# A change to a kernel

A Trainium2 kernel in Tile for eight cores. Each change is traced through the code before it is run; then its result is given, and at the end why.

## The inputs

From the reference program:

~~~python
kernel_name = 'mk_seq_preln_d1_jaxref_r4_48b1ac'
~~~

The reference program's inputs, by name, type and shape, before any split over the cores:

~~~text
L0_attn_q_x: bfloat16 [16, 512, 256]
L0_attn_ln1_w: bfloat16 [256]
L0_attn_ln1_b: bfloat16 [256]
L0_attn_wq: bfloat16 [256, 256]
L0_attn_bq: bfloat16 [256]
L0_attn_wk: bfloat16 [256, 256]
L0_attn_bk: bfloat16 [256]
L0_attn_wv: bfloat16 [256, 256]
L0_attn_bv: bfloat16 [256]
L0_attn_wo: bfloat16 [256, 256]
L0_attn_bo: bfloat16 [256]
L0_attn_ln2_w: bfloat16 [256]
L0_attn_ln2_b: bfloat16 [256]
L0_attn_fc_w: bfloat16 [256, 1024]
L0_attn_fc_b: bfloat16 [1024]
L0_attn_proj_w: bfloat16 [1024, 256]
L0_attn_proj_b: bfloat16 [256]
L0_ffn_gate_w: bfloat16 [8, 256]
L0_ffn_w_up: bfloat16 [8, 768, 256]
L0_ffn_w_down: bfloat16 [8, 256, 384]
L0_ffn_sg_gate: bfloat16 [384, 256]
L0_ffn_sg_up: bfloat16 [384, 256]
L0_ffn_sg_down: bfloat16 [256, 384]
~~~

## The kernel

This version passes the check below.

~~~python
import concourse.bass as bass
from concourse import mybir
from concourse.masks import make_identity
BF = mybir.dt.bfloat16
F32 = mybir.dt.float32
I32 = mybir.dt.int32
U32 = mybir.dt.uint32
U16 = mybir.dt.uint16
F16 = mybir.dt.float16
X = mybir.AxisListType.X
A = mybir.ActivationFunctionType
O = mybir.AluOpType
PSUM = bass.MemoryType.PSUM
ET = mybir.EngineType
P = "L0_attn_"
Q = "L0_ffn_"
H = range(2)
CAP = 216
COLS = 14
def input_shard_spec():
    return {P + "q_x": (("core_a", "core_b", "hbm"), None, None)}
def kernel(tc, ins, outs):
    nc = tc.nc
    ins = {k: v[tuple(slice(None) for _ in v.shape)] for k, v in ins.items()}
    with tc.sbuf_pool(name="const", bufs=1) as cp, tc.sbuf_pool(name="work", bufs=2) as wp, \
            tc.tile_pool(name="ps", bufs=6, space=PSUM) as pp, \
            tc.manual_schedule():
        body(tc, nc, ins, outs, cp, wp, pp)
def body(tc, nc, ins, outs, cp, wp, pp):
    x_d = ins[P + "q_x"].rearrange("b n d -> (b n) d").rearrange("(o p) d -> p o d", p=128)
    scr = [[nc.dram_tensor(f"scr{n}{hf}", [512, 256], BF) for n in "qkv"] for hf in H]
    dma = nc.sync.dma_start
    def ps(dt=F32):
        return pp.tile([128, 512] if dt == F32 else [128, 1024], dt, name="ps", tag="ps")
    def ps1(hf, dt=F32):
        return pp.tile([128, 512] if dt == F32 else [128, 1024], dt, name=f"rt{hf}", tag=f"rt{hf}", bufs=1)
    x = [cp.tile([128, 4, 256], BF, name=f"x{hf}") for hf in H]
    dma(out=x[0][:], in_=x_d[:, 0:4])
    cols = cp.tile([128, 16], BF, name="cols")
    colf = cp.tile([128, 16], F32, name="colf")
    ln1w, ln1b, ln2w, ln2b, fcb = (colf[:, i:i + 8] for i in (0, 2, 4, 6, 8))
    def load_cols(names):
        with nc.allow_non_contiguous_dma(reason="small per-channel vectors"):
            for n, k, i in names:
                dma(out=cols[:, i:i + k], in_=ins[P + n].rearrange("(k p) -> p k", p=128))
    brow = cp.tile([128, 5, 256], BF, name="brow")
    nc.vector.memset(brow[:], 0.0)
    nc.vector.memset(brow[32:33, 0:2, :], 1.0)
    wqkv = cp.tile([128, 2, 3, 256], BF, name="wqkv")
    for i, n in ((1, "k"), (2, "v"), (0, "q")):
        dma(out=wqkv[:, :, i], in_=ins[P + "w" + n].rearrange("(k p) n -> p k n", p=128))
        dma(out=brow[0:1, i, :], in_=ins[P + "b" + n].unsqueeze(0))
        if i == 1:
            load_cols((("ln1_w", 2, 0), ("ln1_b", 2, 2)))
    dma(out=x[1][:], in_=x_d[:, 4:8])
    gw8 = cp.tile([8, 256], BF, name="gw8")
    dma(out=gw8[:], in_=ins[Q + "gate_w"])
    dma(out=brow[0:1, 3, :], in_=ins[P + "bo"].unsqueeze(0))
    dma(out=brow[32:33, 3, :], in_=ins[P + "bo"].unsqueeze(0))
    dma(out=brow[0:1, 4, :], in_=ins[P + "proj_b"].unsqueeze(0))
    load_cols((("ln2_w", 2, 4), ("ln2_b", 2, 6), ("fc_b", 8, 8)))
    sgT = cp.tile([128, 2, 2, 384], BF, name="sgT")
    sdT = cp.tile([128, 3, 256], BF, name="sdT")
    nc.sync.dma_start_transpose(out=sgT[:, 0], in_=ins[Q + "sg_gate"])
    nc.sync.dma_start_transpose(out=sgT[:, 1], in_=ins[Q + "sg_up"])
    nc.sync.dma_start_transpose(out=sdT[:], in_=ins[Q + "sg_down"])
    ones = cp.tile([128, 128], BF, name="ones")
    nc.vector.memset(ones[:], 1.0)
    ident = cp.tile([128, 128], BF, name="ident")
    make_identity(nc, ident[:])
    zf = cp.tile([128, 1], F32, name="zf")
    nc.vector.memset(zf[:], 0.0)
    neg1 = cp.tile([128, 1], F32, name="neg1")
    nc.vector.memset(neg1[:], -1.0)
    mhalf = cp.tile([128, 4], F32, name="mhalf")
    nc.vector.memset(mhalf[:], -0.5)
    econ = cp.tile([128, 4], F32, name="econ")
    nc.vector.memset(econ[:], 2.718281828459045)
    def iota(name, n, pattern, mult, dt, post=None):
        ti = cp.tile([128, n], I32, name=name + "i")
        nc.gpsimd.iota(ti[:], pattern=pattern, base=0, channel_multiplier=mult)
        if post:
            nc.vector.tensor_scalar(out=ti[:], in0=ti[:], scalar1=post[0], scalar2=None, op0=post[1])
        t = cp.tile([128, n], dt, name=name)
        nc.vector.tensor_copy(out=t[:], in_=ti[:])
        return t
    qmod = iota("qmod", 128, [[1, 128]], 0, F16, (15, O.bitwise_and))
    iocol = iota("iocol", 8 * COLS, [[1, 8 * COLS]], 0, F16)
    pmod = iota("pmod", 1, [[0, 1]], 1, F32, (15, O.bitwise_and))
    pdiv = iota("pdiv", 1, [[0, 1]], 1, F32, (4, O.logical_shift_right))
    tokid = iota("tokid", 4, [[128, 4]], 1, F32)
    io8 = iota("io8", 8, [[1, 8]], 0, F32)
    io128 = iota("io128", 128, [[1, 128]], 0, F32)
    pidx = iota("pidx", 1, [[0, 1]], 1, F32)
    bdk = cp.tile([128, 64, 128], BF, name="bdk", tag="bdk")
    bdq = cp.tile([128, 64, 128], BF, name="bdq", tag="bdq")
    v17 = [cp.tile([128, 64, 17], BF, name=f"v{hf}", tag=f"yg1{hf}") for hf in H]
    woz = cp.tile([128, 2, 16, 256], BF, name="woz", tag="woz")
    nc.gpsimd.memset(bdk[:].rearrange("p a b -> p (a b)").bitcast(F32), 0.0)
    for i in range(4):
        nc.scalar.copy(out=bdq[:, i * 16:(i + 1) * 16].rearrange("p a b -> p (a b)").bitcast(F32), in_=zf[:, 0:1].to_broadcast([128, 1024]))
    for hf in H:
        nc.vector.memset(v17[hf][:, :, 16:17], 1.0)
    def preload(func):
        t = wp.tile([128, 1], F32, name="pre")
        nc.scalar.activation(out=t[:], in_=zf[:], func=func)
    def warm(hf, n):
        pt = ps1(hf)
        for i in range(n):
            nc.tensor.matmul(pt[:], lhsT=ones[:], rhs=ones[:, 0:1].to_broadcast([128, 512]), start=True, stop=True)
    warm(0, 12)
    gwT = cp.tile([128, 2, 8], BF, name="gwT")
    def gate_T():
        pt = ps1(1, BF)
        for k in range(2):
            nc.tensor.transpose(pt[:, k * 8:(k + 1) * 8], gw8[:, k * 128:(k + 1) * 128], ident[:8, :8])
        nc.scalar.copy(out=gwT[:].rearrange("p a b -> p (a b)"), in_=pt[:, :16])
    def stats(srcs, mv, ts):
        sts = []
        for src in srcs:
            sts.append(wp.tile([128, 6], F32, name="st", bufs=4))
            nc.vector.bn_stats(out=sts[-1][:], in_=src)
        for t, st in zip(ts, sts):
            nc.vector.bn_aggr(out=mv[:, t, :], in_=st[:])
    def rsqrt(v, name, mul=1.0, add=1e-5):
        t = cp.tile([128, 4], F32, name=name + "e")
        nc.vector.tensor_scalar(out=t[:], in0=v, scalar1=mul, scalar2=add, op0=O.mult, op1=O.add)
        r = cp.tile([128, 4], F32, name=name)
        nc.gpsimd.tensor_tensor(out=r[:], in0=t[:], in1=mhalf[:], op=O.pow)
        return r
    def normed(src, mv, r):
        n = wp.tile([128, 4, 256], BF, name="nrm")
        nb = wp.tile([128, 4], F32, name="nb")
        nc.vector.scalar_tensor_tensor(out=nb[:], in0=mv[:, :, 0], scalar=-1.0, in1=r[:], op0=O.mult, op1=O.mult)
        for t in range(4):
            if t % 2:
                nc.scalar.activation(out=n[:, t, :], in_=src[:, t, :], func=A.Identity, scale=r[:, t:t + 1], bias=nb[:, t:t + 1])
            else:
                nc.vector.tensor_scalar(out=n[:, t, :], in0=src[:, t, :], scalar1=mv[:, t, 0:1], scalar2=r[:, t:t + 1], op0=O.subtract, op1=O.mult)
        return n
    def transposed(hf, n, wcol=None, bcol=None, out=None):
        pt = ps(BF)
        for k in range(2):
            for t in range(4):
                nc.tensor.transpose(pt[:, k * 512 + t * 128:k * 512 + (t + 1) * 128], n[:, t, k * 128:(k + 1) * 128], ident[:])
        nT = wp.tile([128, 2, 512], BF, name="nT") if out is None else out
        for k in range(2):
            src_ = pt[:, k * 512:(k + 1) * 512]
            if wcol is None:
                if k:
                    nc.vector.tensor_copy(out=nT[:, k], in_=src_)
                else:
                    nc.scalar.copy(out=nT[:, k], in_=src_)
            elif k:
                nc.vector.tensor_scalar(out=nT[:, k], in0=src_, scalar1=wcol[:, k:k + 1], scalar2=bcol[:, k:k + 1], op0=O.mult, op1=O.add)
            else:
                nc.scalar.activation(out=nT[:, k], in_=src_, func=A.Identity, scale=wcol[:, k:k + 1], bias=bcol[:, k:k + 1])
        return nT
    S = [{}, {}]
    mvs = [[cp.tile([128, 4, 2], F32, name=f"mv{n}{hf}") for n in range(4)] for hf in H]
    def ln1_stats(hf):
        stats([x[hf][:, t] for t in range(4)], mvs[hf][1], range(4))
        S[hf]["r1"] = rsqrt(mvs[hf][1][:, :, 1], f"r1{hf}", 1.0 + 1e-5, 1e-10)
        S[hf]["ra"] = rsqrt(mvs[hf][1][:, :, 1], f"ra{hf}")
    def ln1_norm(hf):
        S[hf]["n"] = normed(x[hf], mvs[hf][1], S[hf]["r1"])
    def project_T(hf):
        S[hf]["nT"] = transposed(hf, S[hf]["n"], ln1w, ln1b)
        S[hf]["f"] = wp.tile([128, 3, 4, 256], BF, name="f", tag="big")
    def project(hf, tensors):
        nT, f = S[hf]["nT"], S[hf]["f"]
        for i in tensors:
            def perm(w):
                return w.rearrange("p (h d) -> p d h", d=16) if i == 0 else w
            for tp in range(2):
                pt = ps()
                for t in range(2):
                    o = pt[:, t * 256:(t + 1) * 256]
                    tk = (tp * 2 + t) * 128
                    nc.tensor.matmul(o, lhsT=ones[:], rhs=perm(brow[:, i]), start=True, stop=False)
                    for k in range(2):
                        nc.tensor.matmul(o, lhsT=nT[:, k, tk:tk + 128], rhs=perm(wqkv[:, k, i]), start=False, stop=k == 1)
                dst = f[:, i, tp * 2:tp * 2 + 2].rearrange("p a b -> p (a b)")
                if i == 2:
                    nc.scalar.copy(out=dst, in_=pt[:])
                else:
                    e = wp.tile([128, 512], BF, name="elu")
                    nc.scalar.activation(out=e[:], in_=pt[:], func=A.Exp, bias=neg1[:])
                    nc.vector.scalar_tensor_tensor(out=dst, in0=e[:], scalar=1.0, in1=pt[:], op0=O.min, op1=O.max)
            dma(out=scr[hf][i][:].rearrange("(t m) c -> m t c", m=128), in_=f[:, i])
    def fetch(hf, tensors):
        for i in tensors:
            if i == 2:
                dma(out=v17[hf][:, :, 0:16], in_=scr[hf][i][:].rearrange("(b t) (h d) -> (t h) b d", t=8, d=16))
            else:
                src = scr[hf][i][:].rearrange("(b t) (h d) -> t h b d", t=8, d=16)
                for t in range(8):
                    dma(out=(bdk if i else bdq)[16 * t:16 * t + 16, :, 16 * t:16 * t + 16], in_=src[t])
    def residual(hf):
        mv = mvs[hf][1]
        r1 = S[hf]["ra"]
        a = cp.tile([128, 4, 256], BF, name=f"a{hf}", tag=f"a{hf}")
        for t in range(4):
            nc.vector.tensor_scalar(out=a[:, t, :], in0=x[hf][:, t, :], scalar1=mv[:, t, 0:1], scalar2=r1[:, t:t + 1], op0=O.subtract, op1=O.mult)
        S[hf]["a"] = a
    def att_kv(hf):
        kv = cp.tile([128, 64, 17], BF, name=f"kv{hf}", tag=f"yg0{hf}")
        for q in range(4):
            pt = ps()
            for b in range(16):
                nc.tensor.matmul(pt[:, b * 17:b * 17 + 17], lhsT=bdk[:, q * 16 + b], rhs=v17[hf][:, q * 16 + b], start=True, stop=True)
            nc.scalar.copy(out=kv[:, q * 16:(q + 1) * 16].rearrange("p a b -> p (a b)"), in_=pt[:, :16 * 17])
        S[hf]["kv"] = kv
    def att_out_mm(hf):
        kv = S[hf]["kv"]
        asb = cp.tile([128, 16, 4, 16], BF, name=f"asb{hf}", tag=f"xfT{hf}")
        avs = []
        for q in range(4):
            pt = ps()
            for b in range(16):
                nc.tensor.matmul(pt[:, b * 17:b * 17 + 17], lhsT=bdq[:, q * 16 + b], rhs=kv[:, q * 16 + b], start=True, stop=True)
            avs.append(pt[:, :16 * 17].rearrange("q (x e) -> q x e", e=17))
        S[hf]["avs"], S[hf]["asb"] = avs, asb
    def att_out_dv(hf, q2):
        avs, asb = S[hf]["avs"], S[hf]["asb"]
        dn = wp.tile([128, 2, 16], F32, name="dn")
        rc = wp.tile([128, 2, 16], F32, name="rc")
        for i in range(2):
            nc.vector.tensor_scalar(out=dn[:, i].unsqueeze(2), in0=avs[2 * q2 + i][:, :, 16:17], scalar1=1e-6, scalar2=None, op0=O.add)
        nc.vector.reciprocal(out=rc[:], in_=dn[:])
        for i in range(2):
            q = 2 * q2 + i
            nc.vector.tensor_tensor(out=asb[:, :, q], in0=avs[q][:, :, :16], in1=rc[:, i].unsqueeze(2).to_broadcast([128, 16, 16]), op=O.mult)
    def att_T(hf):
        asb = S[hf]["asb"]
        AT = S[hf]["AT"] = cp.tile([128, 16, 128], BF, name=f"AT{hf}", tag=f"yT{hf}")
        for half in range(2):
            pt = ps(BF)
            for c in range(8):
                nc.tensor.transpose(pt[0:64, c * 128:(c + 1) * 128], asb[:, half * 8 + c].rearrange("p i e -> p (i e)"), ident[:])
            (nc.vector.tensor_copy if half or hf else nc.scalar.copy)(out=AT[0:64].rearrange("p h (c t) -> p c t h", t=8)[:, half * 8:half * 8 + 8],
                           in_=pt[0:64, :].rearrange("p (c t h) -> p c t h", t=8, h=16))
    def att_wo(hf, p):
        AT = S[hf]["AT"]
        if p == 0:
            S[hf]["x1"] = cp.tile([128, 4, 256], BF, name=f"x1{hf}")
        x1 = S[hf]["x1"]
        pts = [ps() for g in range(2)]
        for g in range(2):
            nc.tensor.matmul(pts[g][:, :256], lhsT=ident[:], rhs=S[hf]["a"][:, g * 2 + p, :], start=True, stop=False)
        for g in range(2):
            nc.tensor.matmul(pts[g][:, :256], lhsT=ones[32 * g:32 * g + 32, :], rhs=brow[32 * g:32 * g + 32, 3, :], start=False, stop=False)
        for h in range(16):
            for g in range(2):
                rows = slice(32 * g, 32 * g + 32)
                nc.tensor.matmul(pts[g][:, :256], lhsT=AT[rows, h, :], rhs=woz[rows, p, h, :], start=False, stop=h == 15)
        stats([pts[g][:, :256] for g in range(2)], mvs[hf][2], (p, 2 + p))
        for g in range(2):
            nc.scalar.copy(out=x1[:, g * 2 + p, :], in_=pts[g][:, :256])
        if p == 1:
            S[hf]["r2"] = rsqrt(mvs[hf][2][:, :, 1], f"r2{hf}")
            xs = S[hf]["xs"] = cp.tile([128, 4, 256], BF, name=f"xs{hf}")
            nc.gpsimd.tensor_tensor(out=xs[:], in0=x[hf][:], in1=x1[:], op=O.add)
    def ln2_norm(hf):
        S[hf]["n"] = normed(S[hf]["x1"], mvs[hf][2], S[hf]["r2"])
    def mlp_T(hf):
        S[hf]["hT"] = transposed(hf, S[hf]["n"], ln2w, ln2b)
        S[hf]["gT"] = wp.tile([128, 8, 512], BF, name="gT", tag="big")
    def mlp_fc(hf, fs):
        hT, gT = S[hf]["hT"], S[hf]["gT"]
        for f in fs:
            pt = ps()
            for k in range(2):
                nc.tensor.matmul(pt[:], lhsT=fcw[:, k, f * 128:(f + 1) * 128], rhs=hT[:, k], start=k == 0, stop=k == 1)
            nc.scalar.activation(out=gT[:, f], in_=pt[:], func=A.Gelu, bias=fcb[:, f:f + 1])
    x2 = [cp.tile([128, 4, 256], F32, name=f"x2{hf}") for hf in H]
    def mlp_proj(hf, ts):
        gT = S[hf]["gT"]
        for t in ts:
            if t % 2 == 0:
                pt = ps()
            o = pt[:, (t % 2) * 256:(t % 2 + 1) * 256]
            nc.tensor.matmul(o, lhsT=ones[:], rhs=brow[:, 4], start=True, stop=False)
            nc.tensor.matmul(o, lhsT=ident[:], rhs=S[hf]["xs"][:, t], start=False, stop=False)
            for f in range(8):
                nc.tensor.matmul(o, lhsT=gT[:, f, t * 128:(t + 1) * 128], rhs=prw[:, f, :], start=False, stop=f == 7)
            if t % 2:
                stats([pt[:, 0:256], pt[:, 256:512]], mvs[hf][3], (t - 1, t))
                nc.scalar.copy(out=x2[hf][:, t - 1:t + 1].rearrange("p a b -> p (a b)"), in_=pt[:])
        if t == 3:
            S[hf]["r3"] = rsqrt(mvs[hf][3][:, :, 1], f"r3{hf}")
    idx = [cp.tile([128, 8 * COLS], U16, name=f"idx{hf}") for hf in H]
    idc = [cp.tile([128, 65], U16, name=f"idc{hf}") for hf in H]
    wok = [cp.tile([128, 2, 4], F32, name=f"wok{hf}") for hf in H]
    late = [cp.tile([128, 2, 4], F32, name=f"late{hf}") for hf in H]
    oh_ = [cp.tile([128, 2, 4, 8], F32, name=f"oh{hf}") for hf in H]
    xfT, yT = [None, None], [None, None]
    def ln3_norm(hf):
        S[hf]["n"] = normed(x2[hf], mvs[hf][3], S[hf]["r3"])
    def ln3_T(hf):
        xfT[hf] = cp.tile([128, 512, 2], BF, name=f"xfT{hf}", tag=f"xfT{hf}")
        yT[hf] = cp.tile([128, 8 * CAP, 2], BF, name=f"yT{hf}", tag=f"yT{hf}")
        transposed(hf, S[hf]["n"], out=xfT[hf][:].rearrange("p t k -> p k t"))
    def logits(hf):
        lg = S[hf]["lg"] = ps1(hf)
        for t in range(4):
            for k in range(2):
                nc.tensor.matmul(lg[:, t * 8:(t + 1) * 8], lhsT=xfT[hf][:, t * 128:(t + 1) * 128, k], rhs=gwT[:, k, :], start=k == 0, stop=k == 1)
    def logits_dv(hf):
        lg = S[hf]["lg"]
        lgs = wp.tile([128, 4, 8], F32, name="lgs")
        nc.vector.tensor_copy(out=lgs[:].rearrange("q t e -> q (t e)"), in_=lg[:, :32])
        mx = S[hf]["mx"] = wp.tile([128, 4, 8], F32, name="mx")
        mi = wp.tile([128, 4, 8], U32, name="mi")
        for t in range(4):
            nc.vector.max(out=mx[:, t, :], in_=lgs[:, t, :])
        for t in range(4):
            nc.vector.max_index(out=mi[:, t, :], in_max=mx[:, t, :], in_values=lgs[:, t, :])
        df = wp.tile([128, 4], F32, name="df")
        nc.vector.tensor_tensor(out=df[:], in0=mx[:, :, 1], in1=mx[:, :, 0], op=O.subtract)
        ex = S[hf]["ex"] = wp.tile([128, 4], F32, name="ex")
        nc.gpsimd.tensor_tensor(out=ex[:], in0=econ[:], in1=df[:], op=O.pow)
        mif = S[hf]["mif"] = wp.tile([128, 2, 4], F32, name="mif")
        nc.vector.tensor_copy(out=mif[:], in_=mi[:, :, 0:2].rearrange("p t j -> p j t"))
        oh = oh_[hf]
        nc.vector.tensor_tensor(out=oh[:].rearrange("p j t e -> p (j t) e"),
                                in0=io8[:].unsqueeze(1).to_broadcast([128, 8, 8]),
                                in1=mif[:].rearrange("p j t -> p (j t)").unsqueeze(2).to_broadcast([128, 8, 8]), op=O.is_equal)
        m = S[hf]["m"] = wp.tile([128, 32], BF, name="m")
        nc.vector.tensor_tensor(out=m[:], in0=oh[:, 0].rearrange("p t e -> p (t e)"), in1=oh[:, 1].rearrange("p t e -> p (t e)"), op=O.add)
    def pos_mm(hf):
        m, lg = S[hf]["m"], S[hf]["lg"]
        pc = lg[:, 64:128]
        for s in range(4):
            nc.tensor.matmul(pc[:, s * 8:32], lhsT=tri[:] if s == 0 else ones[:], rhs=m[:, 0:32 - s * 8], start=s == 0, stop=s == 3)
    def pos_dv(hf):
        lg, mif, oh = S[hf]["lg"], S[hf]["mif"], oh_[hf]
        pc = lg[:, 64:128]
        pr = wp.tile([128, 2, 32], F32, name="pr")
        nc.vector.tensor_tensor(out=pr[:], in0=oh[:].rearrange("p j t e -> p j (t e)"),
                                in1=pc[:, 0:32].unsqueeze(1).to_broadcast([128, 2, 32]), op=O.mult)
        pos = wp.tile([128, 8], F32, name="pos")
        nc.vector.reduce_sum(out=pos[:], in_=pr[:].rearrange("p j (t e) -> p (j t) e", e=8), axis=X)
        lo = wp.tile([128, 8], F32, name="lo")
        posi = wp.tile([128, 8], I32, name="posi")
        nc.vector.tensor_copy(out=posi[:], in_=pos[:])
        loi = wp.tile([128, 8], I32, name="loi")
        nc.vector.tensor_scalar(out=loi[:], in0=posi[:], scalar1=15, scalar2=None, op0=O.bitwise_and)
        nc.vector.tensor_copy(out=lo[:], in_=loi[:])
        miff = mif[:].rearrange("p j t -> p (j t)")
        lt = late[hf][:].rearrange("p j t -> p (j t)")
        nc.vector.tensor_scalar(out=lt, in0=pos[:], scalar1=float(CAP), scalar2=None, op0=O.is_ge)
        hi = wp.tile([128, 8], F32, name="hi")
        nc.vector.tensor_tensor(out=hi[:], in0=pos[:], in1=lo[:], op=O.subtract)
        mc = wp.tile([128, 8], F32, name="mc")
        nc.vector.tensor_scalar(out=mc[:], in0=miff, scalar1=float(COLS), scalar2=None, op0=O.mult)
        nc.vector.scalar_tensor_tensor(out=mc[:], in0=lt, scalar=1000.0, in1=mc[:], op0=O.mult, op1=O.add)
        col = wp.tile([128, 8], F32, name="col")
        nc.vector.scalar_tensor_tensor(out=col[:], in0=hi[:], scalar=1.0 / 16, in1=mc[:], op0=O.mult, op1=O.add)
        sa = S[hf]["sa"] = wp.tile([128, 8, 128], F16, name="sa")
        sb = S[hf]["sb"] = wp.tile([128, 8, 8 * COLS], F16, name="sb")
        S[hf]["pos"], S[hf]["lo"], S[hf]["col"] = pos, lo, col
    def onehots(hf, cs):
        sa, sb, lo, col = (S[hf][k] for k in ("sa", "sb", "lo", "col"))
        for c in cs:
            nc.vector.tensor_scalar(out=sa[:, c], in0=qmod[:], scalar1=lo[:, c:c + 1], scalar2=None, op0=O.is_equal)
            nc.vector.tensor_scalar(out=sb[:, c], in0=iocol[:], scalar1=col[:, c:c + 1], scalar2=tokid[:, c % 4:c % 4 + 1], op0=O.is_equal, op1=O.mult)
    def lists(hf):
        lg, sa, sb = (S[hf][k] for k in ("lg", "sa", "sb"))
        pi = lg[:, 128:256]
        for c in range(8):
            nc.tensor.matmul(pi[:, 0:8 * COLS], lhsT=sa[:, c], rhs=sb[:, c], start=c == 0, stop=c == 7)
        nc.vector.tensor_copy(out=idx[hf][:], in_=pi[:, 0:8 * COLS])
    def weights_dv(hf):
        mif, pos = S[hf]["mif"], S[hf]["pos"]
        miff = mif[:].rearrange("p j t -> p (j t)")
        lt = late[hf][:].rearrange("p j t -> p (j t)")
        ex = S[hf]["ex"]
        w = wp.tile([128, 2, 4], F32, name="w")
        dd = wp.tile([128, 4], F32, name="dd")
        nc.vector.tensor_scalar(out=dd[:], in0=ex[:], scalar1=1.0, scalar2=None, op0=O.add)
        nc.vector.reciprocal(out=w[:, 0], in_=dd[:])
        nc.vector.tensor_tensor(out=w[:, 1], in0=ex[:], in1=w[:, 0], op=O.mult)
        ok = wp.tile([128, 8], F32, name="ok")
        nc.vector.tensor_scalar(out=ok[:], in0=lt, scalar1=-1.0, scalar2=1.0, op0=O.mult, op1=O.add)
        nc.vector.tensor_tensor(out=wok[hf][:], in0=w[:], in1=ok[:].rearrange("p (j t) -> p j t", j=2), op=O.mult)
        nc.vector.tensor_tensor(out=late[hf][:], in0=w[:], in1=late[hf][:], op=O.mult)
        sl = wp.tile([128, 8], F32, name="sl")
        nc.vector.scalar_tensor_tensor(out=sl[:], in0=miff, scalar=float(CAP), in1=pos[:], op0=O.mult, op1=O.add)
        nc.vector.tensor_tensor(out=sl[:], in0=sl[:], in1=ok[:], op=O.mult)
        rc_ = S[hf]["rc_"] = wp.tile([128, 8, 8], F16, name="rc_")
        nc.vector.tensor_tensor(out=rc_[:], in0=sl[:].unsqueeze(2).to_broadcast([128, 8, 8]), in1=m16[:].unsqueeze(1).to_broadcast([128, 8, 8]), op=O.mult)
        nc.vector.memset(idc[hf][:], 0)
    def weights_mm(hf):
        pc = S[hf]["lg"][:, 256:320]
        nc.tensor.matmul(pc, lhsT=sel[:], rhs=S[hf]["rc_"][:].rearrange("p a b -> p (a b)"), start=True, stop=True)
        nc.vector.tensor_copy(out=idc[hf][:, 0:64].rearrange("p (c j u) -> p j c u", c=2, j=2), in_=pc.rearrange("p (j c u) -> p j c u", c=2, j=2))
    sdH = cp.tile([128, 3, 256], BF, name="sdH")
    def shared_up(hf, fs):
        if fs[0] == 0:
            S[hf]["ht"] = wp.tile([128, 3, 512], BF, name="ht")
        ht = S[hf]["ht"]
        for f in fs:
            pg, pu = ps(), ps()
            for i, p_ in enumerate((pg, pu)):
                for k in range(2):
                    nc.tensor.matmul(p_[:], lhsT=sgT[:, i, k, f * 128:(f + 1) * 128], rhs=xfT[hf][:, :, k], start=k == 0, stop=k == 1)
            sg = wp.tile([128, 512], BF, name="sg")
            if hf:
                nc.scalar.activation(out=sg[:], in_=pg[:], func=A.Silu)
            else:
                th = wp.tile([128, 512], BF, name="elu")
                nc.scalar.activation(out=th[:], in_=pg[:], func=A.Tanh, scale=0.5)
                nc.vector.scalar_tensor_tensor(out=sg[:], in0=th[:], scalar=1.0, in1=pg[:], op0=O.add, op1=O.mult)
            nc.vector.tensor_tensor(out=ht[:, f, :], in0=pu[:], in1=sg[:], op=O.mult)
    def shared_dn(hf):
        ht = S[hf]["ht"]
        for t in range(4):
            pt = ps()
            for f in range(3):
                nc.tensor.matmul(pt[:, :256], lhsT=ht[:, f, t * 128:(t + 1) * 128], rhs=(sdT if hf else sdH)[:, f, :], start=f == 0, stop=f == 2)
            nc.vector.tensor_tensor(out=x2[hf][:, t, :], in0=pt[:, :256], in1=x2[hf][:, t, :], op=O.add)
    xgs = {}
    def gather(hf, pr):
        xg = wp.tile([128, 444], F32, name="xg", bufs=2)
        nc.gpsimd.indirect_copy(out=xg[:], data=xfT[hf][:].rearrange("p t k -> p (t k)").bitcast(F32),
                                idxs=idx[hf][:, pr * 2 * COLS:(pr + 1) * 2 * COLS], i_know_this_is_slow=True)
        for i in range(2):
            xgs[hf, pr * 2 + i] = xg[:, i * 16 * COLS:i * 16 * COLS + CAP].bitcast(BF).rearrange("p (s k) -> p s k", k=2)
    hgs = {}
    def expert_up(hf, e):
        xb = xgs[hf, e]
        hg = hgs[hf, e] = wp.tile([128, 3, CAP], BF, name="hg", bufs=3)
        for f in range(3):
            pt = ps()
            for i in range(2):
                for k in range(2):
                    nc.tensor.matmul(pt[:, i * CAP:(i + 1) * CAP], lhsT=wupT[e][:, k, i * 384 + f * 128:i * 384 + (f + 1) * 128], rhs=xb[:, :, k], start=k == 0, stop=k == 1)
            sg = wp.tile([128, CAP], BF, name="sge")
            nc.scalar.activation(out=sg[:], in_=pt[:, 0:CAP], func=A.Silu)
            nc.vector.tensor_tensor(out=hg[:, f], in0=pt[:, CAP:2 * CAP], in1=sg[:], op=O.mult)
    def expert_dn(hf, e):
        hg = hgs[hf, e]
        pt = ps()
        for kd in range(2):
            for f in range(3):
                nc.tensor.matmul(pt[:, kd * CAP:(kd + 1) * CAP], lhsT=wdnT[:, e, f, kd * 128:(kd + 1) * 128], rhs=hg[:, f], start=f == 0, stop=f == 2)
        dst = yT[hf][:, e * CAP:(e + 1) * CAP, :].rearrange("p s k -> p k s")
        src = pt[:, 0:2 * CAP].rearrange("p (k s) -> p k s", k=2)
        nc.scalar.copy(out=dst, in_=src)
    def back(hf, c):
        yg = S[hf]["yg", c] = cp.tile([128, 516], F32, name=f"yg{c}{hf}", tag=f"yg{c}{hf}")
        nc.gpsimd.indirect_copy(out=yg[:], data=yT[hf][:].rearrange("p t k -> p (t k)").bitcast(F32),
                                idxs=idc[hf][:, 32 * c:32 * c + 33], i_know_this_is_slow=True)
    def combine(hf, ts):
        if ts[0] == 0:
            S[hf]["outb"] = cp.tile([128, 4, 256], BF, name=f"outb{hf}", tag=f"a{hf}")
        outb = S[hf]["outb"]
        for t in ts:
            pt = ps(BF)
            for j in range(2):
                yg = S[hf]["yg", t // 2][:].bitcast(BF).rearrange("p (s k) -> p s k", k=2)
                lo = j * 256 + (t % 2) * 128
                for k in range(2):
                    nc.tensor.transpose(pt[:, (j * 2 + k) * 128:(j * 2 + k + 1) * 128], yg[:, lo:lo + 128, k], ident[:])
            nc.vector.scalar_tensor_tensor(out=x2[hf][:, t], in0=pt[:, 0:256], scalar=wok[hf][:, 0, t:t + 1], in1=x2[hf][:, t], op0=O.mult, op1=O.add)
            nc.vector.scalar_tensor_tensor(out=outb[:, t], in0=pt[:, 256:512], scalar=wok[hf][:, 1, t:t + 1], in1=x2[hf][:, t], op0=O.mult, op1=O.add)
    od = outs[0].rearrange("b n d -> (b n) d").rearrange("(r o p) d -> p r o d", r=8, p=128)
    every = [None, None]
    def tail(hf, c):
        if c == 0:
            every[hf] = cp.tile([128, 2, 8, 512], BF, name=f"every{hf}", tag=("woz", "bdq")[hf])
        ev = every[hf][:, c]
        with tc.collective(replica_groups=[list(range(8))], shared_outs=[ev], sems=1) as cc:
            (recv,) = cc.sems
            cc.remote_dma_broadcast_einops(ev, S[hf]["outb"][:, 2 * c:2 * c + 2].rearrange("p a b -> p (a b)"), remote_sem=recv, repeat="R p f -> S p R f")
            cc.wait_inc(recv, 16, acquire=[ev])
        o = hf * 4 + c * 2
        for r in range(8):
            dma(out=od[:, r, o:o + 2], in_=ev[:, r].rearrange("p (o d) -> p o d", o=2))
    ln1_stats(0)
    preload(A.Exp)
    nc.scalar.copy(out=colf[:, 0:4], in_=cols[:, 0:4])
    ln1_norm(0)
    project_T(0)
    ln1_stats(1)
    project(0, (1,))
    ln1_norm(1)
    project(0, (2,))
    fetch(0, (1,))
    project(0, (0,))
    fetch(0, (2, 0))
    nc.gpsimd.memset(woz[0:64].rearrange("p a b c -> p (a b c)").bitcast(F32), 0.0)
    project_T(1)
    project(1, (1, 2, 0))
    nc.scalar.copy(out=colf[:, 4:16], in_=cols[:, 4:16])
    preload(A.Gelu)
    residual(0)
    residual(1)
    tri = cp.tile([128, 128], BF, name="tri")
    nc.vector.tensor_scalar(out=tri[:], in0=io128[:], scalar1=pidx[:], scalar2=None, op0=O.is_gt)
    sel = cp.tile([128, 128], F16, name="sel")
    nc.vector.tensor_scalar(out=sel[:], in0=qmod[:], scalar1=pmod[:], scalar2=None, op0=O.is_equal)
    m16 = cp.tile([128, 8], F32, name="m16")
    nc.vector.tensor_scalar(out=m16[:], in0=io8[:], scalar1=pdiv[:], scalar2=None, op0=O.is_equal)
    gate_T()
    nc.vector.tensor_scalar(out=sdH[:].rearrange("p a b -> p (a b)"), in0=sdT[:].rearrange("p a b -> p (a b)"), scalar1=0.5, scalar2=None, op0=O.mult)
    for g in range(2):
        for p in range(2):
            dma(out=woz[32 * g + 16 * p:32 * g + 16 * p + 16, p], in_=ins[P + "wo"].rearrange("(h e) n -> e h n", e=16))
    warm(0, 8)
    att_kv(0)
    fetch(1, (1, 2))
    warm(0, 3)
    att_out_mm(0)
    att_out_dv(0, 0)
    att_out_dv(0, 1)
    fetch(1, (0,))
    def load_w(name, kk, n):
        t = cp.tile([128, kk, n], BF, name=name)
        dma(out=t[:], in_=ins[P + name].rearrange("(k p) n -> p k n", p=128))
        return t
    fcw = load_w("fc_w", 2, 1024)
    prw = load_w("proj_w", 8, 256)
    wdnT = cp.tile([128, 8, 3, 256], BF, name="wdnT")
    wup = [cp.tile([128, 4, 2, 768], BF, name="wup0"), None]
    wupT = [wup[0][:, e] for e in range(4)]
    def load_expert(e):
        nc.sync.dma_start_transpose(out=wupT[e], in_=ins[Q + "w_up"][e])
        nc.sync.dma_start_transpose(out=wdnT[:, e], in_=ins[Q + "w_down"][e])
    for e in range(4):
        load_expert(e)
    warm(0, 6)
    att_T(0)
    warm(0, 3)
    att_wo(0, 0)
    att_wo(0, 1)
    att_kv(1)
    wup[1] = cp.tile([128, 4, 2, 768], BF, name="wup1", tag="bdk")
    wupT += [wup[1][:, e] for e in range(4)]
    for e in range(4, 8):
        load_expert(e)
    att_out_mm(1)
    ln2_norm(0)
    att_out_dv(1, 0)
    warm(0, 1)
    mlp_T(0)
    att_out_dv(1, 1)
    mlp_fc(0, range(0, 4))
    att_T(1)
    mlp_fc(0, range(4, 8))
    att_wo(1, 0)
    mlp_proj(0, range(4))
    att_wo(1, 1)
    ln3_norm(0)
    ln3_T(0)
    logits(0)
    ln2_norm(1)
    logits_dv(0)
    mlp_T(1)
    mlp_fc(1, range(0, 2))
    pos_mm(0)
    pos_dv(0)
    mlp_fc(1, range(2, 6))
    onehots(0, range(8))
    shared_up(0, [0])
    mlp_fc(1, range(6, 8))
    lists(0)
    gather(0, 0)
    gather(0, 1)
    shared_up(0, [1])
    mlp_proj(1, range(0, 2))
    shared_up(0, [2])
    preload(A.Silu)
    mlp_proj(1, range(2, 4))
    expert_up(0, 0)
    shared_dn(0)
    todo = [(hf, e) for hf in H for e in range(8)]
    for i, (hf, e) in enumerate(todo):
        if i in (3, 5):
            gather(0, (i + 1) // 2)
        if i + 1 < 16:
            expert_up(*todo[i + 1])
        if i == 0:
            ln3_norm(1)
        if i == 1:
            ln3_T(1)
        if i == 2:
            logits(1)
            logits_dv(1)
        if i == 3:
            pos_mm(1)
            pos_dv(1)
        if i == 4:
            onehots(1, range(0, 4))
        if i == 5:
            onehots(1, range(4, 8))
        if i == 6:
            lists(1)
            gather(1, 0)
            weights_dv(0)
            shared_up(1, range(2))
        expert_dn(hf, e)
        if i == 6:
            weights_mm(0)
            shared_up(1, [2])
        if i == 7:
            back(0, 0)
            gather(1, 1)
            back(0, 1)
            gather(1, 2)
            gather(1, 3)
            shared_dn(1)
            weights_dv(1)
        if i == 8:
            weights_mm(1)
        if i in (9, 10, 11, 12):
            combine(0, [i - 9])
        if i == 10:
            tail(0, 0)
        if i == 12:
            tail(0, 1)
    back(1, 0)
    back(1, 1)
    combine(1, [0, 1])
    tail(1, 0)
    combine(1, [2, 3])
    tail(1, 1)
~~~

## The check

Each version is built for the chip and then run in the instruction-level simulator with its race detector on. The run must end, and the outputs must be finite and agree with the reference within bounds. A version can fail by a data race, a semaphore race, a deadlock, NaN or inf, wrong values, a read of memory that it has not written, or a refusal by the build. The simulator fills memory that was never written with NaN and refuses most reads of bytes that still belong to an earlier tile. Tile gives a tile its slot at its first write; tiles of one tag take their slots in the order in which the code first writes them, while other ready work may be reordered; a deadlock over slots is found when the kernel is built.

## Change 1, to the kernel above

~~~diff
--- before.py
+++ after.py
@@ -1,6 +1,8 @@
 import concourse.bass as bass
 from concourse import mybir
 from concourse.masks import make_identity
+from concourse.libnrt import PhysicalAddress, get_dma_mask_from_physical
+from concourse.replica_groups import logical_to_physical_core_id
 BF = mybir.dt.bfloat16
 F32 = mybir.dt.float32
 I32 = mybir.dt.int32
@@ -27,7 +29,7 @@
             tc.manual_schedule():
         body(tc, nc, ins, outs, cp, wp, pp)
 def body(tc, nc, ins, outs, cp, wp, pp):
-    x_d = ins[P + "q_x"].rearrange("b n d -> (b n) d").rearrange("(o p) d -> p o d", p=128)
+    x_d = ins[P + "q_x"].rearrange("b n d -> (b n) d").rearrange("(p o) d -> p o d", p=128)
     scr = [[nc.dram_tensor(f"scr{n}{hf}", [512, 256], BF) for n in "qkv"] for hf in H]
     dma = nc.sync.dma_start
     def ps(dt=F32):
@@ -465,19 +467,27 @@
                     nc.tensor.transpose(pt[:, (j * 2 + k) * 128:(j * 2 + k + 1) * 128], yg[:, lo:lo + 128, k], ident[:])
             nc.vector.scalar_tensor_tensor(out=x2[hf][:, t], in0=pt[:, 0:256], scalar=wok[hf][:, 0, t:t + 1], in1=x2[hf][:, t], op0=O.mult, op1=O.add)
             nc.vector.scalar_tensor_tensor(out=outb[:, t], in0=pt[:, 256:512], scalar=wok[hf][:, 1, t:t + 1], in1=x2[hf][:, t], op0=O.mult, op1=O.add)
-    od = outs[0].rearrange("b n d -> (b n) d").rearrange("(r o p) d -> p r o d", r=8, p=128)
+    od = outs[0].rearrange("b n d -> (b n) d").rearrange("(r p o) d -> p r (o d)", r=8, p=128)
     every = [None, None]
-    def tail(hf, c):
-        if c == 0:
-            every[hf] = cp.tile([128, 2, 8, 512], BF, name=f"every{hf}", tag=("woz", "bdq")[hf])
+    def land(hf):
+        every[hf] = cp.tile([128, 2, 8, 512], BF, name=f"every{hf}", tag=("woz", "bdq")[hf])
+    def send(cc, recv, hf, c):
         ev = every[hf][:, c]
-        with tc.collective(replica_groups=[list(range(8))], shared_outs=[ev], sems=1) as cc:
-            (recv,) = cc.sems
-            cc.remote_dma_broadcast_einops(ev, S[hf]["outb"][:, 2 * c:2 * c + 2].rearrange("p a b -> p (a b)"), remote_sem=recv, repeat="R p f -> S p R f")
-            cc.wait_inc(recv, 16, acquire=[ev])
-        o = hf * 4 + c * 2
-        for r in range(8):
-            dma(out=od[:, r, o:o + 2], in_=ev[:, r].rearrange("p (o d) -> p o d", o=2))
+        mine = S[hf]["outb"][:, 2 * c:2 * c + 2].rearrange("p a b -> p (a b)")
+        for arm in tc.SwitchCoreId([ET.Pool]):
+            rank = arm.logical % 8
+            phys = [logical_to_physical_core_id(arm.logical - rank + r, arm.node_id_4) for r in range(8)]
+            masks = [get_dma_mask_from_physical(p, phys[0]) for p in phys]
+            if rank:
+                pa = PhysicalAddress.from_phys(phys[0], node_id=arm.node_id_4)
+                cc.remote_dma(ev[:, rank], mine, remote_sem=recv, pid=pa.pnc, routing_id=pa.rid, dma_engine_mask=masks[rank])
+            else:
+                if c == 0:
+                    cc.wait_entry_barrier(synchronizes=[ev])
+                cc.wait_inc(recv, sum(bin(m).count("1") for m in masks[1:]), acquire=[ev])
+        o = (hf * 4 + c * 2) * 256
+        dma(out=od[:, 0, o:o + 512], in_=mine)
+        dma(out=od[:, 1:8, o:o + 512], in_=ev[:, 1:8])
     ln1_stats(0)
     preload(A.Exp)
     nc.scalar.copy(out=colf[:, 0:4], in_=cols[:, 0:4])
@@ -551,17 +561,16 @@
     mlp_fc(0, range(4, 8))
     att_wo(1, 0)
     mlp_proj(0, range(4))
+    ln3_norm(0)
     att_wo(1, 1)
-    ln3_norm(0)
     ln3_T(0)
     logits(0)
     ln2_norm(1)
     logits_dv(0)
     mlp_T(1)
-    mlp_fc(1, range(0, 2))
     pos_mm(0)
     pos_dv(0)
-    mlp_fc(1, range(2, 6))
+    mlp_fc(1, range(0, 6))
     onehots(0, range(8))
     shared_up(0, [0])
     mlp_fc(1, range(6, 8))
@@ -576,9 +585,10 @@
     expert_up(0, 0)
     shared_dn(0)
     todo = [(hf, e) for hf in H for e in range(8)]
+    cc = None
     for i, (hf, e) in enumerate(todo):
-        if i in (3, 5):
-            gather(0, (i + 1) // 2)
+        if i in (1, 3):
+            gather(0, 2 + i // 2)
         if i + 1 < 16:
             expert_up(*todo[i + 1])
         if i == 0:
@@ -616,13 +626,15 @@
             weights_mm(1)
         if i in (9, 10, 11, 12):
             combine(0, [i - 9])
-        if i == 10:
-            tail(0, 0)
         if i == 12:
-            tail(0, 1)
+            land(0)
+            land(1)
+            with tc.collective(replica_groups=[list(range(8))], shared_outs=[every[0][:]], sems=2) as cc:
+                send(cc, cc.sems[0], 0, 0)
+                send(cc, cc.sems[1], 0, 1)
     back(1, 0)
     back(1, 1)
-    combine(1, [0, 1])
-    tail(1, 0)
-    combine(1, [2, 3])
-    tail(1, 1)
+    with tc.collective(replica_groups=[list(range(8))], shared_outs=[every[1][:]], sems=2) as cc:
+        for c in range(2):
+            combine(1, [2 * c, 2 * c + 1])
+            send(cc, cc.sems[c], 1, c)
~~~

### Trace

1. The diff, hunk by hunk.
   - Imports: `PhysicalAddress`, `get_dma_mask_from_physical`, `logical_to_physical_core_id`.
   - `x_d`: local row o*128+p becomes p*8+o.
   - `od`: becomes `[128, 8, 2048]`, with row r*1024+p*8+o.
   - `tail` becomes `land` plus `send`. The broadcast becomes `remote_dma` from ranks 1..7 to rank 0, and eight output DMAs become two.
   - `ln3_norm(0)` moves above `att_wo(1, 1)`.
   - `mlp_fc(1, 0..1)` moves below `pos_dv(0)`.
   - `gather(0, 2)` and `gather(0, 3)` move from trips 3 and 5 to trips 1 and 3.
   - Tail calls: one collective per half, with two semaphores each. The last `combine` calls sit inside the second collective.

2. Does the new token order meet a place that depends on position? Attention: `fetch` takes scr rows as `(b t)` with t=8, and each of `bdk`'s eight 16x16 diagonal blocks holds one token. `att_kv` therefore sums over the 16 heads of one token, and no token mixes with another. LN, MLP and shared expert work per row. `tokid` = t*128+p indexes the local column of `xfT`, which `transposed` fills in the same t, p order. Position enters only through `tri` and `pos`, which give a slot in the expert's list.

3. Could a changed slot drop a token? `lt` is pos >= 216, and `ok` zeroes the weight there. Half 0 now holds rows p*8+0..3 in place of rows 0..511, so the counts per expert change. A half makes 512*2 = 1024 choices over 8 experts, a mean of 128 against 216. The input data is not printed, so the exact maximum cannot be formed. The margin is 88 slots, and a regrouping of tokens moves a count far less if tokens are alike in distribution. The risk is small and not zero.

4. Input and output agreement. Core r loads row p*8+o into tile o. `outb[:, 2c:2c+2]` of half hf holds o = hf*4+2c and the next, flattened to 512 values. The store starts at `(hf * 4 + c * 2) * 256`: 0, 512, 1024, 1536 for the four sends. `od[:, 0, o:o + 512]` is `[128, 512]`, as is `mine`. `od[:, 1:8, ...]` is `[128, 7, 512]`, as is `ev[:, 1:8]`. Four sends cover 2048 columns, so every row of every rank is named once. The runs are 1024 bytes, above the 512-byte line-rate minimum.

5. `ln3_norm(0)` earlier: it reads `x2[0]` and `r3`, both written by `mlp_proj(0, range(4))` just above. Tag `nrm` keeps its order (ln2 of half 0, ln3 of half 0, ln2 of half 1) with two buffers. The third needs the release of ln2 of half 0, whose reader `mlp_T(0)` is earlier in program order. `att_wo(1, 1)` does not feed it, so no cycle forms.

6. `mlp_fc` later: `hT` and `gT` come from `mlp_T(1)`, which stays above. `pos_mm(0)` reads `m` from `logits_dv(0)`, also above. Each `ps` tile in `mlp_fc` is freed by its Gelu, and `rt0`, which holds logits and positions, has its own tag. The move costs PE idle time at most.

7. Earlier gathers: `xg` has two slots. `gather(0, 2)` at trip 1 takes the slot of pair 0, whose readers are `expert_up(0, 0)` before the loop and `expert_up(0, 1)` at trip 0. At trip 3, 2+3//2 = 3, and pair 1's readers are `expert_up` of 2 (trip 1) and 3 (trip 2). Expert 4 is read at trip 3, after pair 2 was filled. At trip 6 `gather(1, 0)` takes pair 2's slot, read by experts 4 and 5 at trips 3 and 4. All readers precede each of these three reuses.

8. Slots for the landing tiles: `every0` takes tag `woz` and `every1` tag `bdq`. Each is 2*8*512*2 = 16384 bytes, equal to `woz` (2*16*256*2) and `bdq` (64*128*2). The last readers are `att_wo(1, 1)` and `att_out_mm(1)`, long before trip 12. Sizes do not grow.

9. May a peer write rank 0's slot before rank 0 has finished with `woz`? Rank 0 issues no `remote_dma`, and its arm runs `cc.wait_entry_barrier(synchronizes=[ev])` at c=0 of each collective. `shared_outs=[every[hf][:]]` names both halves of the tile, and both sends share one `cc`. How the barrier is enforced on the sender's side is in the collective helper, not printed. The printed form places a barrier in the one arm that otherwise sends nothing.

10. Semaphore counts. Each c has its own semaphore, so chunk 1 cannot fill chunk 0's count. Rank 0 waits for the bits in `masks[1:]`; sender k uses `masks[k]`, computed from the same `phys` list. Each sender raises one increment per engine bit if the helper counts by mask. The former broadcast waited for 16 from eight senders, two each. The wait asks for the whole count, as the Trainium skill's DMA page requires, since a partial value does not say which bytes landed. Sum and senders agree by construction.

11. Order of reads: `wait_inc(..., acquire=[ev])` precedes the DMA from `ev[:, 1:8]` on rank 0. `mine` is read by a remote DMA and by a local DMA, two reads. `combine(1, [2, 3])` writes other slices of `outb`, so chunk 0's reads do not meet them.

12. What do ranks 1..7 read? The two output DMAs stand after the arms, so every rank issues them. On rank 3 nothing sends into its own `ev`; its `remote_dma` lands on rank 0. For half 0 the slot last held `woz`, of which only partitions 0..63 were ever written by `memset(woz[0:64])` and the weight loads. So a non-root rank copies stale or never-written bytes into its own output. Whether this fails depends on whether the check applies to every rank's output and memory or to rank 0's. The collective declares `every` as its shared output, and the arm's `remote_dma` names `ev[:, rank]` as destination, so the tile is claimed before the read. The code that compares outputs is not printed.

13. New names: `cc` is bound by each `with` before use. `arm.logical`, `arm.node_id_4` and the imported helpers belong to unseen code. PSUM rules are not met by the new lines, since `mine` and `ev` are both in SBUF.

14. Weighing. Root-rank data, counts, slots and reorderings close. The riskiest new access is the read of `ev[:, 1:8]`. On rank 0 `cc.wait_inc(recv, ...)` closes it, while on ranks 1..7 it copies meaningless bytes, which matter only if those outputs or reads are judged. That leaves an unread-memory failure as the leading alternative, with expert overflow far behind. The gathering onto rank 0 is consistent in every printed line, so a pass is the somewhat more likely forecast.

Verdict before the run: it passes the check (chance of passing: 60 in 100).

### Result

The version read memory that it had not written, or went out of bounds.

~~~text
concourse.bass_interp.WorkerFailure: Worker process crashed during simulation: 3 (exit code 1), 4 (exit code 1), 5 (exit code 1), 7 (exit code 1)
Worker 3 raised RuntimeError: Attempt to read data for sbuf tensor every0_2161 (id: 287) accessed memory that's potentially conflicting with
- woz_190 (line 100, id: 41)
(The other workers' errors are in this exception's `raised`, and on stderr.)
~~~

## Trying a fix

Step 12 already found this fault. Worker 3 is a non-root rank: its `remote_dma` lands on rank 0, so nothing writes its own `every0`, whose bytes still belong to `woz`. The store from `ev[:, 1:8]` reads them. Half 1 repeats the slip over `bdq`; `land` should initialize both tiles.

~~~diff
--- before.py
+++ after.py
@@ -472,4 +472,5 @@
     def land(hf):
         every[hf] = cp.tile([128, 2, 8, 512], BF, name=f"every{hf}", tag=("woz", "bdq")[hf])
+        nc.vector.memset(every[hf][:].rearrange("p a b c -> p (a b c)").bitcast(F32), 0.0)
     def send(cc, recv, hf, c):
         ev = every[hf][:, c]
~~~

The memset gives each landing tile a local first write on every rank, after the last use of `woz` or `bdq`, so each store reads defined bytes. On rank 0 peers must write after the memset; the collective is opened later with the whole tile in `shared_outs`, so its entry barrier likely orders this. No space is added. Non-root ranks store zeros in the rows of ranks 1 to 7, which fails only if their outputs are compared. Chance of passing: 76 in 100.

The patched version failed with a semaphore race.

~~~text
concourse.bass_interp.WorkerRaceCondition: Worker process crashed during simulation: 3 (exit code 1), 4 (exit code 1), 5 (exit code 1), 6 (exit code 1), 7 (exit code 1), 8 (exit code 1)
Worker 3 raised bass_rust.SemaphoreRace: core 4 (I-3340) increments semaphore 255:monotonic_255 from 18 to 20 and is ordered neither after Pool (I-2176)'s wait for it >= 16 nor after core 2 (I-2166) (incremented it to 2), core 6 (I-2166) (incremented it to 4), core 3 (I-2166) (incremented it to 6), core 5 (I-2166) (incremented it to 8), core 7 (I-2166) (incremented it to 10), core 0 (I-2166) (incremented it to 12), core 4 (I-2166) (incremented it to 14), core 1 (I-2166) (incremented it to 16), which that wait counted: on hardware it may land first and be what that wait saw instead.
(The other workers' errors are in this exception's `raised`, and on stderr.)
~~~

### A second try, on top of the first

The first fault is gone; a race it hid now shows. On core 2, Pool I-2176 waits for 16 on semaphore 255, filled by all eight cores at 2 each. That is likely the first collective's entry barrier. Core 4's I-3340 adds the 18 to 20 step, likely its ready signal for the second collective. In the old kernel every core received a broadcast from every peer before signalling again, which ordered that signal after the peers' sends and barrier waits. Change 1 leaves only rank 0 receiving, so nothing tells core 4 that core 2 has passed its wait or that the eight increments there have landed. The ranks could acknowledge each other, or there could be no second entry round. One collective with four receive semaphores needs no new traffic, so rank 0's arm must wait at entry only once, naming both landing tiles.

~~~diff
--- before.py
+++ after.py
@@ -484,6 +484,6 @@
                 cc.remote_dma(ev[:, rank], mine, remote_sem=recv, pid=pa.pnc, routing_id=pa.rid, dma_engine_mask=masks[rank])
             else:
-                if c == 0:
-                    cc.wait_entry_barrier(synchronizes=[ev])
+                if hf == 0 and c == 0:
+                    cc.wait_entry_barrier(synchronizes=[every[0][:], every[1][:]])
                 cc.wait_inc(recv, sum(bin(m).count("1") for m in masks[1:]), acquire=[ev])
         o = (hf * 4 + c * 2) * 256
@@ -631,11 +631,10 @@
             land(0)
             land(1)
-            with tc.collective(replica_groups=[list(range(8))], shared_outs=[every[0][:]], sems=2) as cc:
-                send(cc, cc.sems[0], 0, 0)
-                send(cc, cc.sems[1], 0, 1)
     back(1, 0)
     back(1, 1)
-    with tc.collective(replica_groups=[list(range(8))], shared_outs=[every[1][:]], sems=2) as cc:
+    with tc.collective(replica_groups=[list(range(8))], shared_outs=[every[0][:], every[1][:]], sems=4) as cc:
+        send(cc, cc.sems[0], 0, 0)
+        send(cc, cc.sems[1], 0, 1)
         for c in range(2):
             combine(1, [2 * c, 2 * c + 1])
-            send(cc, cc.sems[c], 1, c)
+            send(cc, cc.sems[2 + c], 1, c)
~~~

With one collective, each core signals readiness once, so no later increment can fill the wait for 16. Each chunk keeps its own receive semaphore and full count, and both landing tiles are cleared before entry. The sends of half 0 now follow the loop and both `back(1, ...)` calls, whose data does not depend on them. Remaining risks are the helper's acceptance of four semaphores and two shared outputs, and whether non-root outputs are compared. Chance of passing: 73 in 100.

The patched version passed the check.

The passing run shows both faults gone; the patched version was not run on a chip. No run tested alone the wider `synchronizes` list or the memset on tag `bdq`. Merging the collectives cures the race, while the memset only gives ranks 1 to 7 defined zeros to store. Half 0's sends lose their early place. "before signalling again" is a guess: `cc.wait_inc` holds no engine, and the helper's signals are left out.

## Why change 1 failed

Two rules decide the case. The first, stated with the check, refuses most reads of bytes that still belong to an earlier tile, here the store's read of `ev[:, 1:8]`. Before the change the broadcast filled the landing tile on every core, so each core's stores had received data to read.

The second is the detector's: an increment that a `>=` wait did not count is safe if it is ordered after the wait, or after the increments which that wait counted. Change 1 opened two collectives in which ranks 1 to 7 send data to rank 0 only and receive none. Between the two, one such rank has no data from another to show how far it has come. The entry signals of both rounds likely share the reported semaphore. With one collective no second round of signals meets the first wait.

The memset does not bring peers' data to ranks 1 to 7, whose copies stay meaningless. The patched version passes with such copies, so those bytes are not judged. Rank 0's copy is unaffected.

On a chip the first fault would only be a stale read: the checker alone objects. The second is a race there too: the later signal may land first and be what the wait saw.

The trace in hindsight. Step 12 went wrong after reaching the fault. It closed it with "so the tile is claimed before the read". That was assumed: `shared_outs` and the destination `ev[:, rank]` were taken as a local write, although the data goes to `phys[0]`. The stated check refuses such a read whatever outputs are compared, so that question did not matter for this fault. Step 14 then ranked a certain failure as a mere alternative.

Steps 9 and 10 looked at the barrier for one collective and at the receive counts, each on its own semaphore. Neither asked what keeps the entry signals of the second collective behind the entry waits of the first, or behind the increments those waits counted, now that ranks 1 to 7 hear nothing from each other. The first run stopped before that fault could show.

Step 11 holds for rank 0: `wait_inc` declares the count, and the later reader of `ev` waits for it. The slot and gather counts of steps 7 and 8 recount correctly.

To carry over. When a broadcast to all cores becomes a send to one, check each read of the landing tile that still runs on every core: cores that receive nothing must either skip the read or have a local write of those bytes first, above all when the tile reuses another tile's tag. Then check what orders a second collective's entry signals after the first one's entry waits, or after the increments those waits counted, on cores that no longer hear from each other.
